# A change to a kernel

A Trainium2 kernel in Tile. Each change is traced through the code before it is run; then its result is given, and at the end why.

## The inputs

From the reference program:

~~~python
kernel_name = 'mk_rec_standalone_d1_rec_5a0562'
def setup_inputs(seed: int = 0):
    np.random.seed(seed)
    _w = jnp.asarray
    def _rec_inputs():
        import jax
        import jax.numpy as jnp
        _rk = jax.random.key(seed)
        r_x = -0.000520686 + 1.00062 * jax.random.normal(jax.random.fold_in(_rk, 1), (1024, 64, 16), jnp.float32)
        return r_x
    r_x = _rec_inputs()
    def _L0_rec_setup():
        import jax, jax.numpy as jnp
        import numpy as np
        B, F, E = (2048, 64, 16)
        CROSS = [128, 128, 128]
        def _cin_forward(x, Ws, bs, fc_w, fc_b, split_half=True):
            x0 = x
            h = x
            xs = []
            n = len(Ws)
            for i in range(n):
                z = jnp.einsum('bfe,bge->bfge', x0, h)
                Bn, f0, fh, e = z.shape
                z = z.reshape(Bn, f0 * fh, e)
                y = jnp.einsum('oc,bce->boe', Ws[i], z) + bs[i][None, :, None]
                if split_half and i != n - 1:
                    half = y.shape[1] // 2
                    x_i, h = (y[:, :half, :], y[:, half:, :])
                else:
                    x_i, h = (y, y)
                xs.append(x_i)
            pooled = jnp.sum(jnp.concatenate(xs, axis=1), axis=2)
            return pooled @ fc_w.T + fc_b
        key = jax.random.key(seed)
        ks = jax.random.split(key, 16)
        x = jax.random.normal(ks[0], (B, F, E), dtype=jnp.float32)
        prev = F
        ws, bs = ([], [])
        fc_in = 0
        for i, out_ch in enumerate(CROSS):
            in_ch = F * prev
            s = 1.0 / np.sqrt(in_ch)
            ws.append(jax.random.uniform(ks[1 + 2 * i], (out_ch, in_ch), jnp.float32, -s, s))
            bs.append(jax.random.uniform(ks[2 + 2 * i], (out_ch,), jnp.float32, -s, s))
            if i != len(CROSS) - 1:
                out_ch //= 2
            prev = out_ch
            fc_in += prev
        sfc = 1.0 / np.sqrt(fc_in)
        fc_w = jax.random.uniform(ks[10], (1, fc_in), jnp.float32, -sfc, sfc)
        fc_b = jax.random.uniform(ks[11], (1,), jnp.float32, -sfc, sfc)
        return {'x': x, 'W0': ws[0], 'b0': bs[0], 'W1': ws[1], 'b1': bs[1], 'W2': ws[2], 'b2': bs[2], 'fc_w': fc_w, 'fc_b': fc_b}
    _L0_rec_all = _L0_rec_setup()
    _L0_rec_in = {k: v for k, v in _L0_rec_all.items() if k in ('W0', 'b0', 'W1', 'b1', 'W2', 'b2', 'fc_w', 'fc_b', )}
    del _L0_rec_all
    return {
        "r_x": r_x,
        "L0_rec_W0": _L0_rec_in["W0"],
        "L0_rec_b0": _L0_rec_in["b0"],
        "L0_rec_W1": _L0_rec_in["W1"],
        "L0_rec_b1": _L0_rec_in["b1"],
        "L0_rec_W2": _L0_rec_in["W2"],
        "L0_rec_b2": _L0_rec_in["b2"],
        "L0_rec_fc_w": _L0_rec_in["fc_w"],
        "L0_rec_fc_b": _L0_rec_in["fc_b"],
    }
~~~

## The kernel

This version passes the check below.

~~~python
from contextlib import ExitStack
import concourse.bass as bass
import concourse.tile as tile
from concourse import mybir
from concourse._compat import with_exitstack
F32 = mybir.dt.float32
AF = mybir.ActivationFunctionType
ALU = mybir.AluOpType
AX = mybir.AxisListType
F = 64
E = 16
B = 1024
CB = 32
N = CB * E
H2 = N // 2
CUT = 24
NCH = B // CB
NI = 4
NJ = 4
NT = NI * NJ
XR = 128 + NI
EXT = 96
HEAD = [2, 3, 0, 1]
NF = len(HEAD)
KEPT = HEAD[-2:]
NV = 260
QS = 16.0
NZ = 14
SPAN = 31
NPAIR = NCH // 2 - 3
GROUPS = [(j, i) for j in range(2) for i in range(NI)]
LATE = 4
FIRST = 7
LAST = 6
ROWS = {**{g: g for g in range(7)}, "plain": 7}
@with_exitstack
def cin_kernel(ctx, tc, xra, xrb, xrd, wh, w0r, w1h, w2t, wx1, wx0, vec, lin, out):
    nc = tc.nc
    ctx.enter_context(tc.manual_schedule())
    const = ctx.enter_context(tc.tile_pool(name="const", bufs=1))
    xp = ctx.enter_context(tc.tile_pool(name="xp", bufs=3))
    sp = ctx.enter_context(tc.tile_pool(name="sp", bufs=2))
    ps = ctx.enter_context(tc.tile_pool(name="ps", bufs=2, space=bass.MemoryType.PSUM))
    dr = ctx.enter_context(tc.tile_pool(name="dr", bufs=1, space=bass.MemoryType.DRAM))
    halves = [slice(0, F), slice(F, 128)]
    turns = {"acc": [0, 1, 2, 3], "set": [4, 5], "y": [6, 7]}
    def bank(name, where, shape=(128, N)):
        if isinstance(where, str):
            n = turns[where].pop(0)
            turns[where].append(n)
        else:
            n = where
        return ps.tile(list(shape), F32, tag=f"bank{n}", name=name, bufs=1)
    def is_turned(k):
        return int(k > 0 and k % 2 == 0)
    def const_tile(name, shape):
        return const.tile(shape, F32, tag=name, name=name)
    blocks = [const_tile(f"z{n}", [128, NI, N]) for n in range(NZ)]
    vacant, left = list(range(NZ)), {}
    def take(uses=1):
        n = vacant.pop(0)
        left[n] = uses
        return n
    def used(n, times=1):
        left[n] -= times
        assert left[n] >= 0
        if left[n] == 0:
            vacant.append(n)
    def flat(n):
        return blocks[n].rearrange("p i n -> p (i n)")
    vs = const_tile("vs", [128, NV])
    fc2, bh1, bh2 = vs[:, 0:1], vs[:, 1:2], vs[0:64, 2:3]
    fcb, fcr = vs[:, 3:4], vs[:, 68:196]
    misc = bank("misc", "acc")
    zeros = nc.const_aps.tensor(0.0, [128, 128])
    for n in (128,) * 5 + (96,):
        nc.tensor.matmul(misc[:, 0:n], zeros, zeros[:, 0:n], start=True, stop=True)
    shift = const_tile("shift", [128, 96])
    nc.gpsimd.memset(shift, 0.0)
    for base in (0, 64, -64):
        nc.gpsimd.affine_select(
            out=shift, in_=shift, compare_op=ALU.not_equal, fill=1.0, base=base,
            pattern=[[-1, 96]], channel_multiplier=1,
        )
    ones = const_tile("ones", [128, 2])
    nc.gpsimd.memset(ones, 0.0)
    nc.gpsimd.memset(ones[0:64, 0:1], 1.0)
    nc.gpsimd.memset(ones[64:128, 1:2], 1.0)
    w_all = const_tile("w_all", [128, NT, 128])
    ws = const_tile("ws", [128, 4, 2 * NI, F])
    v1, v0, dh, dq, dqh = (const_tile(n, [128, F]) for n in ("v1", "v0", "dh", "dq", "dqh"))
    md2 = const_tile("md2", [128, 2, F])
    res = const_tile("res", [128, 128])
    snaps = [const_tile(f"snap{n}", [128, N]) for n in range(4)]
    uu = const_tile("uu", [128, 2, N])
    xas, xbs, xxs, xss, quads = {}, {}, {}, {}, {}
    def load_xa(c, at=slice(0, NI), queues=(nc.sync,)):
        if c not in xas or at.start == 0:
            xas[c] = xp.tile([128, NI, N], F32, tag="xa", name=f"xa_{c}")
        rows = 128 // len(queues)
        for n, queue in enumerate(queues):
            queue.dma_start(
                out=xas[c][rows * n : rows * (n + 1), at, :],
                in_=bass.AP(
                    tensor=xra.tensor, offset=c * XR * N + (at.start + rows * n) * N,
                    ap=[[N, rows], [1, (at.stop - at.start) * N]],
                ),
            )
    def quarter(c, j):
        xbs.setdefault(c, {})[j] = xp.tile([128, N], F32, tag="xb", name=f"xb_{c}_{j}", bufs=9)
        return xbs[c][j]
    def load_xb(c, *js):
        for j in js or range(NJ):
            nc.sync.dma_start(out=quarter(c, j), in_=xrb[c, :, j, :])
    def pair_tile(kept, name, k):
        if k not in kept:
            kept[k] = sp.tile([128, N], F32, tag=name, name=f"{name}_{k}")
        return kept[k]
    def load_xx(k):
        for n in range(2):
            nc.sync.dma_start(out=pair_tile(xxs, "xs", k)[halves[n]], in_=xra[2 * k + n, 0:F])
    def quarter_tile(g, m, tag):
        kept = quads.setdefault(g, {})
        kept[m] = sp.tile([128, N], F32, tag=tag, name=f"quad_{g}_{m}")
        return kept[m]
    def load_quarters(g, *parts, tags=("xx", "d")):
        for m in parts:
            nc.sync.dma_start(out=quarter_tile(g, m, tags[m // 2]), in_=xrd[ROWS[g], m])
    def load_turned(k):
        for n in range(2):
            nc.sync.dma_start(out=pair_tile(xss, "xs", k)[halves[1 - n]], in_=xra[2 * k + n, 0:F])
    def copy_x(c):
        k, x = c // 2, xas[c][:, 0, :]
        nc.scalar.copy(pair_tile(xxs, "xx", k)[halves[c % 2]], x[halves[c % 2]])
    def quad_bank(g, m):
        xbs["quad", g, m] = bank(f"quad_d_{g}_{m}", "y")
        nc.scalar.copy(xbs["quad", g, m], quads[g][m + 1])
    def quad_product(g, m):
        out = quads[g][2 + m // 2]
        nc.vector.tensor_tensor(out, xbs["quad", g, m], quads[g][m], ALU.mult)
    def quad_pair(when, g, m):
        at(when - 2.6, quad_bank, g, m)
        at(when, quad_product, g, m)
    def load_chunk(c):
        load_xa(c)
        load_xb(c)
    c0, c1, c2, c3 = HEAD
    w0b = take()
    w0t = blocks[w0b]
    w2b = [take(), take()]
    w2s = [flat(n) for n in w2b]
    w1b = take()
    w1s = flat(w1b)
    for i in range(NI):
        load_xa(c0, slice(i, i + 1), (nc.sync, nc.scalar) if i == 0 else (nc.sync,))
        nc.sync.dma_start(out=w0t[:, i, :], in_=wh if i == 0 else w0r[:, i - 1, :])
        if i == 0:
            load_xa(c1, slice(0, 1))
    load_xa(c1, slice(1, 4))
    nc.sync.dma_start(out=vs, in_=vec)
    w0s = [w0t[:, i, :].rearrange("p (j v g) -> p j v g", v=2, g=F) for i in range(NI)]
    xb_gps = [quarter("gps", n) for n in range(3)]
    for k in range(2):
        nc.sync.dma_start(out=w2s[k], in_=w2t[k])
    nc.sync.dma_start(out=w1s[:, 0 : 2 * N], in_=w1h[:, 0 : 2 * N])
    load_xa(c2)
    load_xb(c2, 0)
    nc.sync.dma_start(out=w1s[:, 2 * N :], in_=w1h[:, 2 * N :])
    load_xb(c2, 1, 2, 3)
    def shifted(c, j, tag):
        xbs.setdefault(c, {})[j] = bank(f"xp_{c}_{j}", tag)
    def shift_pair(c, js):
        for r, j in enumerate(js):
            for h in range(2):
                at = 4 * j + 3 + 16 * h
                nc.tensor.matmul(
                    xbs[c][j][halves[h]], shift[halves[r], at : at + F],
                    xas[c][halves[r], 0, :], start=True, stop=True,
                )
    w0p = bank("w0p", "set", (128, 2, NJ, F))
    for j, tag in ((1, "y"), (0, "acc"), (2, "set"), (3, "acc")):
        shifted(c0, j, tag)
    shift_pair(c0, (0, 1))
    shift_pair(c0, (2, 3))
    acc = const_tile("acc", [128, 2, NCH // 2, CB])
    hb = const_tile("hb", [128, NF // 2, N])
    accs, zs, ys = {}, {}, {}
    def new_acc(c, n=N, tag="acc"):
        accs[c] = bank(f"acc_{c}", tag, (128, n))
    def product(c, j, first=0, last=NI, engine=nc.vector, uses=1):
        if first == 0:
            zs[c, j] = take(uses)
        at = slice(first, last)
        engine.tensor_tensor(
            blocks[zs[c, j]][:, at, :], xas[c][:, at, :],
            xbs[c][j].unsqueeze(1).to_broadcast([128, last - first, N]), ALU.mult,
        )
    def half_contract(c, *js, last=None):
        for j in js:
            for i in range(NI):
                nc.tensor.matmul(
                    accs[c][halves[i % 2]], w_all[:, j * NI + i, 0:64], blocks[zs[c, j]][:, i, :],
                    start=(j == 0 and i < 2), stop=(j == last and i > 1),
                )
            used(zs[c, j])
    def half_contract_column(c, i, js):
        for j in js:
            for n in range(2):
                nc.tensor.matmul(
                    accs[c][halves[n]], w_all[:, j * NI + i, 0:64],
                    blocks[zs[c, j]][:, i, n * H2 : (n + 1) * H2],
                    start=(i == 0 and j == js[0]), stop=(i == NI - 1 and j == js[-1]),
                )
            if i == NI - 1:
                used(zs[c, j])
    def keep_h1(c):
        if c != c0:
            h, k = halves[c % 2], c // 2
            nc.scalar.activation(hb[h, k, :], accs[c][halves[0]], AF.Identity, bias=bh1[halves[0]])
            nc.scalar.copy(snaps[k][h], accs[c][halves[1]])
            return
        for n in range(2):
            nc.scalar.activation(
                hb[halves[c % 2], c // 2, n * H2 : (n + 1) * H2], accs[c][halves[n]],
                AF.Identity, bias=bh1[halves[n]],
            )
    def head_q_tile(k, j, i):
        t = j * NI + i
        for c in (2 * k, 2 * k + 1):
            nc.tensor.matmul(
                accs[c][halves[1 - c % 2]], w_all[:, t, 64:128], blocks[zs[c, j]][:, i, :],
                start=(t == 0), stop=False, skip_group_check=True,
            )
            used(zs[c, j])
    def factors(c):
        h, acc_c = halves[c % 2], accs[c]
        q = snaps[3][h]
        nc.scalar.activation(
            q, acc_c[64 - h.start : 128 - h.start], AF.Identity, scale=1.0 / QS
        )
        if c in HEAD:
            nc.vector.tensor_tensor(acc_c[h], acc_c[h], hb[h, c // 2, :], ALU.add)
            nc.vector.tensor_tensor(uu[h, 0, :], acc_c[h], q, ALU.mult)
            return
        nc.vector.scalar_tensor_tensor(uu[h, 0, :], acc_c[h], bh1[h], q, ALU.add, ALU.mult)
    def x_v0x(k, to=1):
        nc.vector.scalar_tensor_tensor(
            uu[:, to, :], ys[k], cx, (xss if k > 2 else xxs)[k], ALU.add, ALU.mult
        )
    def sums(k, rows=slice(0, 128), of=slice(0, 2), half=slice(0, CB), at=None):
        nc.vector.tensor_reduce(
            acc[rows, of, k, half],
            uu[rows, of if at is None else at, E * half.start : E * half.stop].rearrange("p k (b e) -> p k b e", e=E),
            AX.X,
            ALU.add,
        )
    def h1_weights(i):
        nc.vector.tensor_tensor(
            w_all[:, i:NT:NI, 0:64], w0s[i][:, :, 0, :], w0p[:, i % 2], ALU.add
        )
    def on_chip(c, j, n):
        nc.scalar.copy(xb_gps[n], xbs[c][j])
        xbs[c][j] = xb_gps[n]
    new_acc(c0, H2)
    shifted(c1, 0, "acc")
    shifted(c1, 3, "y")
    shift_pair(c1, (0, 3))
    nc.scalar.copy(w0p[:, 0], w0s[0][:, :, 1, :])
    h1_weights(0)
    on_chip(c0, 1, 0)
    for i in range(NI):
        for j in (0, 2, 3):
            product(c0, j, i, i + 1)
        product(c0, 1, i, i + 1, engine=nc.gpsimd)
        for n in ((1,), (2, 3), (), ())[i]:
            nc.scalar.copy(w0p[:, n % 2], w0s[n][:, :, 1, :])
            h1_weights(n)
        if i == 0:
            on_chip(c1, 3, 1)
        if i == 2:
            used(w0b)
            for j in (1, 2):
                shifted(c1, j, "y")
            shift_pair(c1, (1, 2))
            on_chip(c1, 2, 2)
        half_contract_column(c0, i, (1, 0, 2, 3) if i else (0, 2, 1, 3))
    new_acc(c1)
    load_xa(c3)
    load_xb(c3, 0, 3, 1, 2)
    fv2 = const_tile("fv2", [128, 32])
    nc.scalar.activation(fv2, fc2.to_broadcast([128, 32]), AF.Identity, scale=QS)
    keep_h1(c0)
    for j in (3, 2):
        product(c1, j, engine=nc.gpsimd)
    product(c1, 0, 0, 2)
    product(c1, 0, 2, 4)
    product(c1, 1)
    v2b = take()
    v2r = flat(v2b)[:, 0:1024].rearrange("p (n c) -> p n c", n=2)
    v2t = res[:, 0:F]
    for n in range(2):
        pv = bank(f"pv2_{n}", ("set", "y")[n])
        for k in range(4):
            nc.tensor.matmul(
                pv[32 * k : 32 * k + 32], fv2, w2s[n][:, k * 512 : (k + 1) * 512],
                start=True, stop=True,
                tile_position=(0, 32 * k),
            )
        nc.vector.transpose(v2r[:, n, :], pv)
        used(w2b[n])
        if n == 0:
            half_contract(c1, 0, 3)
    v2q = v2r.rearrange("p n (s r) -> p (n s) r", r=32)[:, :, 0]
    for h in range(2):
        at = slice(32 * h, 32 * h + 32)
        nc.vector.tensor_copy(v2t[halves[h], at], v2q[halves[h]])
        nc.scalar.copy(v2t[halves[1 - h], at], v2q[halves[h]])
    used(v2b)
    half_contract(c1, 1)
    mb = take()
    m_sb = blocks[mb]
    pms = [
        bank(f"pm_{m}", tag)
        for m, tag in enumerate(("acc", "set", "y", "y"))
    ]
    for m in (0, 1):
        for n in range(2):
            for h in range(2):
                nc.tensor.matmul(
                    pms[m + 2 * n][halves[h ^ n]], v2t[halves[h]],
                    w1s[halves[h], (2 * m + n) * N : (2 * m + n + 1) * N], start=True, stop=True,
                )
    used(w1b)
    cx = const_tile("cx", [128, 1])
    pcx = bank("pcx", "acc", (128, 1))
    for to in halves:
        nc.tensor.matmul(pcx[to], v2t[0:64], bh2, start=True, stop=True)
    half_contract(c1, 2, last=2)
    for m in (0, 2, 1, 3):
        nc.scalar.copy(m_sb[:, m, :], pms[m])
    md = dr.tile([EXT, EXT, F], F32, tag="md", name="md")
    row = EXT * F
    def m_ap(f1, f2, dims):
        return bass.AP(tensor=md.tensor, offset=md.offset + f1 * row + f2 * F, ap=dims)
    m_rows = m_sb.rearrange("p m c -> p (m c)")
    for half, queue in enumerate((nc.sync, nc.scalar)):
        queue.dma_start(
            out=m_ap(0, 32 * half, [[row, F], [1, 32 * F]]), in_=m_rows[halves[half]]
        )
    nc.sync.dma_start(out=m_ap(64, 32, [[row, 32], [1, 32 * F]]), in_=m_rows[64:96])
    nc.sync.dma_start(out=m_ap(32, 64, [[row, 32], [1, 32 * F]]), in_=m_rows[32:64])
    nc.sync.dma_start(out=m_ap(64, 64, [[row, 32], [1, 4 * F]]), in_=m_rows[0:32, 0 : 4 * F])
    nc.sync.dma_start(
        out=m_ap(64, 68, [[row, 4], [4 * F, 7], [1, 4 * F]]),
        in_=m_rows[0:4, 4 * F :].rearrange("p (k c) -> p k c", c=4 * F),
    )
    linear = const_tile("linear", [128, 384])
    nc.sync.dma_start(
        out=linear, in_=bass.AP(tensor=lin.tensor, offset=lin.offset, ap=[[0, 128], [1, 384]])
    )
    used(mb)
    xb2 = bank(f"xp_{c2}_{NJ - 1}", "set")
    nc.scalar.copy(xb2, xbs[c2][NJ - 1])
    xbs[c2][NJ - 1] = xb2
    for j in (0, 1):
        xb3 = bank(f"xp_{c3}_{j}", "y")
        nc.scalar.copy(xb3, xbs[c3][j])
        xbs[c3][j] = xb3
    nc.scalar.activation(cx, pcx, AF.Identity, scale=1.0 / QS)
    keep_h1(c1)
    for c in KEPT:
        copy_x(c)
    new_acc(c2)
    for j in range(NJ):
        product(c2, j, uses=1 + NI)
    product(c3, NJ - 1, engine=nc.gpsimd, uses=1 + NI)
    nc.gpsimd.tensor_tensor(
        ws[:, 0], w_all[:, 8:16, 0:64], w_all[:, 0:8, 0:64], ALU.subtract
    )
    half_contract(c2, *range(NJ), last=3)
    msb = take()
    ms = flat(msb).rearrange("p (v t g) -> p v t g", v=2, g=F)
    nc.gpsimd.memset(ms[halves[0], 1, NI - 1], 0.0)
    def skewed(f1, f2, dims):
        at = len(dims) - 2
        return m_ap(f1, f2, dims[:at] + [[row + F, F]] + dims[at:])
    queues = (nc.sync, nc.scalar)
    def read_columns(j, queue, half):
        n = NI - (j == half == 0)
        queue.dma_start(
            out=ms[halves[half], 1, j * NI : j * NI + n],
            in_=skewed(0, 16 * half + 4 * j + 3, [[row, n], [1, F]]),
        )
    def read_rows(js, queue, half):
        queue.dma_start(
            out=ms[halves[half], 0].rearrange("p (j i) g -> p j (i g)", i=NI)[:, js],
            in_=skewed(
                16 * half + 4 * js.start + 3, 0, [[4 * row, js.stop - js.start], [1, NI * F]]
            ),
        )
    for half, queue in enumerate(queues):
        read_rows(slice(0, 1), queue, half)
        read_columns(0, queue, half)
        read_rows(slice(1, NJ), queue, half)
        for j in range(1, NJ):
            read_columns(j, queue, half)
    new_acc(c3)
    for j in range(NJ - 1):
        product(c3, j, uses=1 + NI)
    keep_h1(c2)
    half_contract(c3, 0, 3, 1, 2, last=2)
    load_xa(4)
    load_xb(4, 3, 0, 1, 2)
    for n, (f1, f2) in enumerate(((0, 32), (32, 0))):
        nc.sync.dma_start(
            out=md2[:, n, :], in_=m_ap(f1, f2, [[0, 4], [row + F, 32], [1, F]])
        )
    def q_weights(j):
        at = slice(j * NI, (j + 1) * NI)
        nc.vector.tensor_tensor(w_all[:, at, 64:128], ms[:, 0, at], ms[:, 1, at], ALU.add)
    keep_h1(c3)
    def add_h1(k, h):
        nc.vector.tensor_tensor(hb[h, k, :], hb[h, k, :], snaps[k][h], ALU.add)
    add_h1(1, halves[1])
    for j in range(2):
        q_weights(j)
    cst = const_tile("cst", [128, 1])
    csl = const_tile("csl", [128, 2])
    turned = const_tile("turned", [128, 2])
    for n in range(2):
        nc.gpsimd.memset(turned[halves[n], n : n + 1], 0.0)
        nc.gpsimd.memset(turned[halves[n], 1 - n : 2 - n], 1.0)
    nc.gpsimd.memset(acc[:, 1, 1, CUT:], 0.0)
    ops = []
    def at(when, fn, *args, **flags):
        ops.append((when, len(ops), fn, args, flags))
    def zipped(when, *columns):
        for n, column in enumerate(columns):
            for m, job in enumerate(column):
                if job is not None:
                    at(when + m + n / len(columns), *job)
    def mm(out, w, rhs, start=False, stop=False):
        nc.tensor.matmul(out, w, rhs, start=start, stop=stop, skip_group_check=True)
    wxs = {}
    def load_wx(v, wx):
        wxs[v] = take()
        nc.sync.dma_start(out=flat(wxs[v]), in_=wx)
    def weigh(v, fc):
        w = flat(wxs[v]).rearrange("p (k c) -> p k c", c=F)
        nc.gpsimd.tensor_tensor(w, w, fc.unsqueeze(1).to_broadcast([128, 32, F]), ALU.mult)
    def add_up(v):
        w = flat(wxs[v]).rearrange("p (k c) -> p k c", c=F)
        nc.vector.tensor_reduce(shift[:, 32 * v : 32 * v + 32], w, AX.X, ALU.add)
        used(wxs[v])
    def place(v, out, scale):
        for m in range(2):
            for h in halves:
                nc.scalar.activation(
                    out[h, 32 * m : 32 * m + 32],
                    shift[halves[m], 32 * v : 32 * v + 32], AF.Identity, scale=scale,
                )
    def turn(to, of):
        for r in range(4):
            nc.scalar.copy(to[32 * r : 32 * r + 32], of[32 * (r ^ 1) : 32 * (r ^ 1) + 32])
    def second(c, j):
        out = bank(f"xp_{c}_{j}", "y")
        nc.scalar.copy(out, xbs[c][j])
        xbs[c][j] = out
    def plain_product(when, c, j):
        at(when - 2.6, second, c, j)
        at(when, product, c, j, uses=NI)
    def new_y(k, where):
        ys[k] = bank(f"y_{k}", where)
    def lane(v, x, outs, far, product, far_outs):
        return [
            [(out, v, x[0], *rest) for out, *rest in outs],
            [(out, v, x[1], cols, False) for out, cols, _ in outs],
            [(out, far, product, *rest) for out, *rest in far_outs],
        ]
    def run_lanes(lanes):
        turned = {"v1": (v1, md2[:, 1]), "v0": (v0, md2[:, 0])}
        for step in range(3):
            for n in range(2):
                for (row, _), jobs in sorted(lanes.items()):
                    if n >= len(jobs[step]):
                        continue
                    out, w, x, cols, start = jobs[step][n]
                    if isinstance(w, str):
                        w = turned[w][row % 2 ^ step]
                    r = slice(32 * row, 32 * row + 32)
                    mm(out, w[r], x[r, cols], start=start)
    everything = slice(0, N)
    def plain_extras():
        xl, xh, d = (quads["plain"][m] for m in range(3))
        lanes = {}
        for row, c in enumerate((0, 1, 4, 5)):
            h, q = c % 2, 1 - c % 2
            lanes[row, q] = lane(
                "v1", (xl, xh), [(accs[c][halves[q]], everything, False)],
                dq, d, [(accs[c][halves[q]], everything, False)],
            )
            lanes[row, h] = lane(
                "v0", (xl, xh), [(ys[c // 2][halves[h]], everything, True)],
                dh, d, [(accs[c][halves[h]], everything, c < 2)],
            )
        run_lanes(lanes)
    def contract(c, j, i, start=False):
        t, z = j * NI + i, blocks[zs[c, j]][:, i, :]
        start = start and t == 0
        for n in range(2):
            m = n ^ (c % 2)
            mm(accs[c][halves[n]], w_all[:, t, 64 * m : 64 * (m + 1)], z, start=start)
        used(zs[c, j])
    def contract_half(c, j, i, n):
        t = j * NI + i
        mm(
            accs[c][halves[n]], w_all[:, t, 64 * (1 - n) : 64 * (2 - n)],
            blocks[zs[c, j]][:, i, :],
        )
        used(zs[c, j], 0.5)
    def contract_all(when, c, start=False):
        for t in range(NT):
            at(when + t, contract, c, t // NI, t % NI, start)
    ROLES = {}
    def pair_bank(p, name):
        if name not in p:
            n = (p["k"] - 3) % 2
            if not ROLES:
                ROLES["even"] = [turns["acc"][m] for m in (0, 1)]
                ROLES["three"] = [*turns["set"], turns["acc"][2]]
                ROLES["odd"] = turns["acc"][3]
            c = (p["k"] - 3) // 2
            if name == "delta":
                where = ROLES["odd"] if n else ROLES["even"][1]
            elif name == "alpha":
                where = ROLES["three"][c % 3] if n else ROLES["even"][0]
            else:
                where = ROLES["three"][(c + 1 + n) % 3]
            p[name] = bank(f"{name}_{p['k']}", where)
        return p[name]
    def alpha(p):
        return pair_bank(p, "alpha")[p["A"]]
    def delta(p):
        return pair_bank(p, "delta")[p["O"]]
    def beta(p):
        return pair_bank(p, "alpha")[p["O"]]
    def gamma(p):
        return pair_bank(p, "gamma")[p["O"]]
    def spare(p):
        return pair_bank(p, "delta")[p["A"]]
    def w_job(p, out, w, t, name, start=False):
        j, i = t // NI % 2, t % NI
        b = p[name][j]
        mm(out(p), w[:, t], blocks[b][:, i, :], start=start)
        used(b)
    FIRST_ROW, SECOND_ROW = GROUPS[:NI], GROUPS[NI:]
    def w_run(p, out, w, name, start=False, at_t=0, order=GROUPS):
        return [
            (w_job, p, out, w, j * NI + i + at_t, name, start and n == 0)
            for n, (j, i) in enumerate(order)
        ]
    def p1_run(p, order, start=True):
        return w_run(p, alpha, wq_all, "X", start, order=order)
    def p7_run(p, order, start=True):
        return w_run(p, delta, s3, "T3", start, order=order)
    wh_all, wq_all = w_all[:, :, 0:64], w_all[:, :, 64:128]
    s1, s2, s3, s4 = (ws[:, n] for n in range(4))
    def w_product(p, c, j, name, uses, engine=nc.vector):
        p.setdefault(name, {})[j % 2] = b = take(uses)
        engine.tensor_tensor(
            blocks[b], xas[c], xbs[c][j].unsqueeze(1).to_broadcast([128, NI, N]), ALU.mult
        )
    def w_both(p, j):
        bank = xbs[p["b"]][j + 2]
        nc.vector.tensor_tensor(bank, bank, xbs[p["b"]][j], ALU.add)
        xbs[p["b"]][j] = bank
    def w_mix(p, j, out, in0, in1, first=0, last=NI):
        p.setdefault(out, {})
        if j not in p[out]:
            p[out][j] = p["X"][j] if j and p["k"] > 3 else take(9)
        o, x, y = p[out][j], p[in0][j], p[in1][j]
        if in1 == "B21" and j == p["k"] % 2 ^ 1:
            nc.gpsimd.dma_start(out=blocks[o], in_=blocks[y], accum_op=ALU.add)
            return
        nc.gpsimd.tensor_tensor(
            *(blocks[b][:, first:last] for b in (o, x, y)),
            ALU.subtract if in1 == "T3" else ALU.add,
        )
        if last < NI:
            return
        for b in (x, y):
            if b != o:
                used(b)
    def snap_p1(p):
        nc.scalar.copy(beta(p), alpha(p))
    def snap_u2(p):
        nc.scalar.activation(p["t"][p["O"]], alpha(p), AF.Identity, bias=bh1[p["A"]])
    def snap_p7(p):
        nc.scalar.copy(p["hs"][p["A"]], delta(p))
    def w_hb(p):
        to = p["hs"] if p["late"] else p["t"]
        nc.vector.scalar_tensor_tensor(
            to[p["A"]], alpha(p), bh1[p["A"]], p["hs"][p["A"]], ALU.add, ALU.add
        )
    def w_ha(p):
        rows = p["O"] if p["late"] else slice(0, 128)
        nc.vector.tensor_tensor(p["hs"][rows], p["delta"][rows], p["t"][rows], ALU.add)
    def snap_spare(p):
        nc.scalar.copy(hb[p["A"], 0, :], spare(p))
    def w_qb(p):
        nc.vector.tensor_tensor(alpha(p), alpha(p), hb[p["A"], 0, :], ALU.add)
    def w_uu(p):
        nc.vector.scalar_tensor_tensor(
            uu[:, 0], p["alpha"], 1.0 / QS, p["hs"], ALU.mult, ALU.mult
        )
    def make_pair(t, p, when, mixed):
        a, b = p["a"], p["b"]
        for when, c, j, name, uses in (
            (when[0], b, 2, "B22", 5), (when[1], b, 0, None, 0), (when[2], b, 0, "T3", 9),
            (when[3], a, 0, "X", 5), (when[4], b, 3, "B22", 5), (when[5], b, 1, None, 0),
            (when[6], b, 1, "T3", 9), (when[7], a, 1, "X", 13 if p["k"] > 3 else 5), (when[8], a, 2, "B21", 5),
            (when[9], a, 3, "B21", 5),
        ):
            if name is None:
                at(t + when, w_both, p, j)
                continue
            if name == "B21" and j == 2 and p["k"] == 3:
                at(t + when, w_product, p, c, j, name, uses, engine=nc.gpsimd)
                continue
            if name != "T3":
                ahead = 3.3 if p["k"] > 4 and name == "B22" and j == 2 else 2.7
                if p["k"] == 3 and name == "X" and j == 1:
                    ahead = 10.9
                at(t + when - ahead, second, c, j)
            at(t + when, w_product, p, c, j, name, uses)
        t2, t1, t4 = ("T2", "X", "T3"), ("T3", "B22", "T2"), ("T2", "T2", "B21")
        for when, j, names in zip(
            mixed, (0, 1, 1, 0, 1, 1, 0), (t2, (*t2, 0, 2), (*t2, 2), t1, t1, t4, t4)
        ):
            if names == t4 and j and p["k"] % 2:
                at(t + when - 1.5, w_mix, p, j, *names, 0, 2)
                names = (*t4, 2)
            at(t + when, w_mix, p, j, *names)
        at(t + 29, lambda: used(p["B21"][p["k"] % 2 ^ 1]))
    def p4_run(p):
        order = SECOND_ROW + FIRST_ROW if p["k"] % 2 else GROUPS
        return w_run(p, delta, wh_all, "T2", at_t=2 * NI, order=order)
    def first_fill(p):
        return p4_run(p)[-LATE : -LATE // 2]
    def second_fill(p):
        return p4_run(p)[-LATE // 2 :]
    def late_run(p, out=alpha, first=0, last=2 * NI):
        return w_run(p, out, s4, "B22", out is gamma)[first:last]
    def pair_lanes(lanes, r, n, tiles):
        xl, xh, da, db = tiles
        y, cols = ys[r["k"]], {"A": r["k"] % 2, "O": 1 - r["k"] % 2}
        b_main, b_other = (spare, alpha) if r["late"] else (alpha, spare)
        for chunk, side, main, other, own, there in (
            ("b", "A", b_main, b_other, 2 * n + 1, 2 * n), ("a", "O", beta, delta, 2 * n, 2 * n + 1),
        ):
            late = r["late"] and chunk == "b"
            lanes[own, cols[side]] = lane(
                "v1", (xl, xh), [(main(r), everything, late)],
                dqh if late else dq, da, [(main(r), everything, False)],
            )
            lanes[there, cols[side]] = lane(
                "v0", (xl, xh), [(y[r[side]], everything, True)],
                dh, db, [(other(r), everything, chunk == "b" and not late)],
            )
    def joint_extras(q, p):
        tiles, lanes = [quads[p["k"] // 2 - 2][m] for m in range(4)], {}
        for n, r in enumerate((q, p)):
            ys[r["k"]] = pair_bank(r, "y")
            pair_lanes(lanes, r, n, tiles)
        run_lanes(lanes)
    def window(t, p, a_column, o_column, p1, p7, u2):
        zipped(t, *(a_column, o_column)[:: -1 if p["k"] % 2 else 1])
        at(t + p1 - 0.4, snap_p1, p)
        at(t + p7 - 0.2, snap_p7, p)
        at(t + u2 - 0.4, snap_u2, p)
    def first_window(t, p, after, left):
        window(
            t, p,
            p1_run(p, GROUPS) + left[1][:2] + w_run(p, alpha, s2, "T2")
            + left[1][2:] + w_run(p, alpha, s1, "T3"),
            p7_run(p, GROUPS) + left[0][:2]
            + w_run(p, beta, wq_all, "B21", False, 2 * NI) + left[0][2:]
            + p1_run(after, FIRST_ROW) + p4_run(p)[:-LATE],
            8, 8, 18,
        )
    def a_leads(t, p, before, after):
        window(
            t, p,
            p1_run(p, SECOND_ROW, False) + first_fill(before) + w_run(p, alpha, s2, "T2")
            + second_fill(before)
            + w_run(p, alpha, s1, "T3") + p7_run(after, FIRST_ROW),
            p7_run(p, GROUPS) + late_run(before) + w_run(p, beta, wq_all, "B21", False, 2 * NI)
            + p4_run(p)[:-LATE],
            4, 8, 14,
        )
        at(t + 15.9, joint_extras, before, p)
        at(t + 24, snap_spare, p)
    def o_leads(t, p, before, after):
        cross = w_run(p, beta, wq_all, "B21", False, 2 * NI)
        lead = late_run(p, gamma, 0, NI) if after is None else p1_run(after, FIRST_ROW)
        window(
            t, p,
            p1_run(p, SECOND_ROW + FIRST_ROW) + first_fill(before) + w_run(p, alpha, s2, "T2")
            + second_fill(before) + w_run(p, alpha, s1, "T3"),
            p7_run(p, SECOND_ROW, False) + late_run(before)
            + cross[:-2] + lead[:2] + cross[-2:] + lead[2:] + p4_run(p)[:-LATE],
            8, 4, 18,
        )
    def end_pair(t, p, whens):
        hb_, ha, uu_, xv, add = whens
        at(t + hb_, w_hb, p)
        at(t + ha, w_ha, p)
        if p["late"]:
            at(t + uu_ - 0.05, w_qb, p)
        at(t + uu_, w_uu, p)
        at(t + xv, x_v0x, p["k"])
        at(t + add, sums, p["k"])
    def load_pair(t, p, b0, a0, b1, a1):
        a, b = p["a"], p["b"]
        at(t + b0, load_xa, b)
        at(t + b0, load_xb, b, 2, 0)
        at(t + a0, load_xa, a)
        at(t + a0, load_xb, a, 0)
        at(t + b1, load_xb, b, 3, 1)
        at(t + a1, load_xb, a, 1, 2, 3)
        early, k = p["k"] > 3, p["k"]
        if k == NCH // 2 - 1:
            at(t - 6, load_quarters, LAST, 3, 2, 1, 0)
            at(t + 1.2, load_turned, k)
            quad_pair(t + 17.5, LAST, 2)
            return
        g = (k - 3) // 2
        if not p["late"]:
            at(t + (25 if early else 11), load_quarters, g, 3, 2, 1, 0)
        at(t + 1.2, load_turned, k)
        quad_pair(t + (6.9 if p["late"] else 31 + 4.5 if early else 27), g, 0 if p["late"] else 2)
    def last_q_weights():
        q_weights(NJ - 1)
        used(msb)
    def w_sums(m):
        h, q = w_all[:, 8 * m : 8 * m + 8, 0:64], w_all[:, 8 * m : 8 * m + 8, 64:128]
        if m:
            nc.gpsimd.tensor_tensor(ws[:, 3], q, ws[:, 1], ALU.subtract)
            nc.gpsimd.tensor_tensor(dq, md2[:, 0, :], md2[:, 1, :], ALU.add)
            nc.gpsimd.tensor_tensor(dh, vs[:, 4:68], vs[:, 196:260], ALU.add)
            nc.gpsimd.tensor_tensor(dqh, dq, dh, ALU.subtract)
            nc.scalar.activation(ws[:, 1], ws[:, 1], AF.Identity, scale=-1.0)
            return
        nc.gpsimd.tensor_tensor(ws[:, 2], h, q, ALU.subtract)
        nc.gpsimd.tensor_tensor(ws[:, 1], ws[:, 0], q, ALU.add)
    for c in KEPT:
        at(-17, new_acc, c, tag="set")
    for m in range(NT):
        at(m - 16, head_q_tile, 0, m // NI, m % NI)
    at(-15, q_weights, 2)
    at(-14, last_q_weights)
    at(-16, w_sums, 0)
    at(-6.9, w_sums, 1)
    for j, when in enumerate((-12.3, -10.5, -6)):
        plain_product(when, 4, j)
    T0 = 33
    at(-7, load_chunk, 5)
    at(-6.7, load_wx, 0, wx0)
    at(-0.1, load_wx, 1, wx1)
    for when, c in ((-7, 4), (1, 5)):
        at(when, copy_x, c)
    for v, fc, mul, add, put in ((0, fcr[:, 0:64], 4, 16.6, 16.65), (1, fcr[:, 64:128], 5, 16.7, 16.75)):
        at(mul, weigh, v, fc)
        at(add, add_up, v)
        at(put, place, v, v1 if v else v0, QS if v else 1.0)
        at(put + 3, turn, md2[:, v], v1 if v else v0)
    for j in range(2):
        plain_product(-3 + 2.6 * j, 5, j)
    for when, c, j in ((-12, 4, 3), (-2, 5, 2), (-1, 5, 3)):
        at(when, product, c, j, engine=nc.gpsimd, uses=NI)
    for k in (0, 2):
        at(-0.6, new_y, k, "acc")
        at(27.5, x_v0x, k, k // 2)
        at(27.9, sums, k, slice(0, 128), slice(1, 2), slice(0, CB), slice(k // 2, k // 2 + 1))
    for c in (4, 5):
        at(-0.5, new_acc, c)
    contract_all(0, 4, start=True)
    for t in range(NT - 3):
        at(16 + t, contract, 5, t // NI, t % NI, True)
    at(8, load_quarters, "plain", 0, 1, tags=("xs",))
    at(8, quarter_tile, "plain", 2, "d")
    quad_pair(21, "plain", 0)
    at(27.1, plain_extras)
    for c in (0, 1):
        at(34.5, factors, c)
    at(34.6, sums, 0, slice(0, 128), slice(0, 1))
    for c, when in ((4, 15.5), (5, 21.4)):
        at(T0 + when, factors, c)
    at(T0 + 29.1, sums, 2, slice(0, 128), slice(0, 1))
    pairs = [
        {
            "k": k, "A": halves[k % 2], "O": halves[1 - k % 2],
            "b": 2 * k + k % 2, "a": 2 * k + 1 - k % 2,
            "hs": snaps[2 * (k % 2)], "t": snaps[3 - 2 * (k % 2)], "late": k % 2 == 0,
        }
        for k in range(3, 3 + NPAIR)
    ]
    for n, p in enumerate(pairs):
        t = T0 + SPAN * n
        q, after = pairs[n - 1], pairs[n + 1] if n + 1 < NPAIR else None
        if n == 0:
            load_pair(t, p, -39.9, -33.3, -39.8, -27)
            make_pair(
                t, p, (-23.4, -20.7, -20.4, -16.5, -17.2, -16.8, -15.8, -5.2, -13.5, 3),
                (-14, -5.1, -5, 7.2, 12.4, 17.6, 15.9),
            )
            first_window(
                t, p, after, [[(contract_half, 5, 3, i, h) for i in (1, 2, 3)] for h in range(2)]
            )
        else:
            load_pair(t, p, -34, -28, -27.8, -27.7)
            make_pair(
                t, p, (-21.4, -18.7, -18.4, -15.8, -12.2, -9.5, -6.1, -6.2 if n % 2 else -2, 1.6, 4.2),
                (-5, 1.6, 3.6, 7.2 if n % 2 else 0.2, 12.4, 18.6, 18.5 if n % 2 else 16.9),
            )
            (a_leads if n % 2 else o_leads)(t, p, q, after)
            if n % 2:
                end_pair(t, q, (0.7, 21.4, 21.5, 21.3, 36))
            else:
                end_pair(t, q, (0.7, 22.3, 22.4, 9.9, 36))
    NP = NCH // 2
    QP = NP // 4
    res = res.rearrange("p (k b) -> p k b", b=CB)
    outs = out.rearrange("(k h b) o -> h k (b o)", h=2, b=CB)
    po = []
    def pool(k0, k1, part=0, rows=ones, **flags):
        g, at = k0 // QP, slice(k0 % QP, (k1 - 1) % QP + 1)
        nc.tensor.matmul(
            po[0][32 * g : 32 * g + 2, at, :], rows, acc[:, part, k0:k1, :],
            tile_position=(0, 32 * g), skip_group_check=True, **flags,
        )
    def finish(k0, k1, queue):
        g, at = k0 // QP, slice(k0 % QP, (k1 - 1) % QP + 1)
        rows = slice(32 * g, 32 * g + 2)
        nc.scalar.activation(
            res[rows, at, :], po[0][rows, at, :], AF.Identity, bias=cst[rows]
        )
        queue.dma_start(out=outs[:, k0:k1, :], in_=res[rows, at, :])
    def linear_terms():
        for m, factor in enumerate((fcr, linear[:, 256:384])):
            terms = linear[:, 128 * m : 128 * m + 128]
            nc.gpsimd.tensor_tensor(terms, terms, factor, ALU.mult)
    def constants():
        total = csl[:, 0:1]
        nc.vector.tensor_reduce(total, linear[:, 0:256], AX.X, ALU.add)
        nc.scalar.activation(cst, total, AF.Identity, bias=fcb, scale=float(E))
        nc.scalar.activation(csl, cst.to_broadcast([128, 2]), AF.Identity, scale=1.0 / (128 * E))
    at(-15.4, add_h1, 0, slice(0, 128))
    at(-15.8, linear_terms)
    at(-13.8, constants)
    t, q = T0 + SPAN * NPAIR, pairs[-1]
    first, cuts = slice(0, CUT), (slice(0, E * CUT), slice(E * CUT, N))
    ends, hxs = [], []
    def new_ends():
        for n, cols in enumerate(cuts):
            ends.append(
                bank(f"q_{n}", (ROLES["three"][2], ROLES["odd"])[n], (128, cols.stop - cols.start))
            )
    def end_q(c, t, n):
        z = zs[c, t // NI]
        mm(
            ends[n][halves[1 - c % 2]], w_all[:, t, 64:128], blocks[z][:, t % NI, cuts[n]],
            start=(t == 0 and n == 0),
        )
        used(z, 0.5)
    def end_extras():
        hx = bank("hx", "y")
        hxs.append(hx)
        for k, where in ((q["k"], ROLES["three"][0]), (1, "y")):
            new_y(k, where)
        tiles, lanes = [quads[LAST][m] for m in range(4)], {}
        pair_lanes(lanes, q, 0, tiles)
        for c in (2, 3):
            h, o = c % 2, 1 - c % 2
            outs = [(ends[n][halves[o]], cuts[n], n == 1) for n in range(2)]
            lanes[c, o] = lane(
                "v1", tiles[:2], outs,
                dq, tiles[2], [(out, cols, False) for out, cols, _ in outs],
            )
            lanes[c, h] = lane(
                "v0", tiles[:2], [(ys[1][halves[h]], everything, True)],
                dh, tiles[2], [(hx[halves[h]], everything, True)],
            )
        run_lanes(lanes)
    def end_h():
        hx, h = hxs.pop(), hb[:, 1, :]
        nc.vector.tensor_tensor(h, hx, h, ALU.add)
        for n in range(2):
            nc.scalar.copy(snaps[3][halves[1 - n]], h[halves[n]])
    def end_uu(n):
        cols = cuts[n]
        nc.vector.scalar_tensor_tensor(
            uu[:, 0, cols], ends[n], 1.0 / QS, snaps[3][:, cols], ALU.mult, ALU.mult
        )
    def end_gamma():
        at_a = snaps[0][q["A"]]
        nc.scalar.copy(at_a, gamma(q))
        nc.vector.tensor_tensor(alpha(q), alpha(q), at_a, ALU.add)
    def quarters():
        return [(0, 1), (2, QP)] + [(n, n + QP) for n in range(QP, NP, QP)]
    def exchanged():
        return snaps[1][:, 0 : (NP - 3) * CB].rearrange("p (k b) -> p k b", b=CB)
    def exchange():
        for n in range(2):
            nc.scalar.copy(exchanged()[halves[n]], acc[halves[1 - n], 1, 3:NP, :])
    def add_parts():
        for k0, k1 in ((0, 1), (2, 3)):
            done = acc[:, :, k0:k1, :]
            nc.vector.tensor_tensor(done[:, 0], done[:, 0], done[:, 1], ALU.add)
        done = acc[:, 0, 3:NP, :]
        nc.vector.tensor_tensor(done, done, exchanged(), ALU.add)
        po.append(bank("po", ROLES["three"][0], (128, QP, CB)))
    def pools():
        for k in range(0, NP, QP):
            pool(k, k + QP, start=True, stop=k > 0)
        for m in quarters():
            finish(*m, nc.sync)
    for n in (2, 3):
        at(t - 34 + 6 * (n - 2), load_xa, n)
        at(t - 33.5 + 6 * (n - 2), load_xb, n)
    quad_pair(t - 3, LAST, 0)
    at(t - 11.9, load_xx, 1)
    for when, c, j in ((-21.4, 2, 0), (-18.6, 3, 0), (-15.8, 2, 1), (-12.2, 3, 1), (-6.1, 2, 2), (-4.2, 3, 2)):
        plain_product(t + when, c, j)
    for when, c in ((-5, 2), (0, 3)):
        at(t + when, product, c, NJ - 1, engine=nc.gpsimd, uses=NI)
    end_pair(t, q, (0.7, 12.5, 12.9, 9.5, 13.4))
    at(t + 12.2, end_gamma)
    at(t - 0.1, new_ends)
    zipped(
        t,
        [(end_q, 3, m, 0) for m in range(FIRST)] + p4_run(q)[-LATE:]
        + [(end_q, 3, m, 0) for m in range(FIRST, NT)],
        [(end_q, 2, m, 0) for m in range(FIRST)] + late_run(q, first=NI)
        + [(end_q, 2, m, 0) for m in range(FIRST, NT)],
    )
    at(t + 6.9, end_extras)
    at(t + 9.9, end_h)
    at(t + 13.9, exchange)
    at(t + 13.6, x_v0x, 1)
    at(t + 13.7, sums, 1, of=slice(0, 1), at=slice(1, 2))
    t += 23
    at(t - 8, add_parts)
    at(t - 0.2, end_uu, 0)
    at(t - 0.1, sums, 1, of=slice(1, 2), half=first, at=slice(0, 1))
    zipped(
        t,
        *[[(end_q, c, m, 1) for m in range(NT)] for c in (3, 2)]
    )
    at(t + 8, pools)
    for when, n, fn, args, flags in sorted(ops, key=lambda op: op[:2]):
        fn(*args, **flags)
    last = cuts[1]
    end_uu(1)
    pool(1, 2, 1, rows=turned, start=False, stop=True)
    pl = bank("pl", ROLES["three"][1], (2, N - E * CUT))
    nc.tensor.matmul(pl, ones, uu[:, 1, last], start=True, stop=False)
    nc.tensor.matmul(
        pl, csl, nc.const_aps.tensor(1.0, [128, N - E * CUT]), start=False, stop=False
    )
    nc.tensor.matmul(pl, turned, uu[:, 0, last], start=False, stop=True)
    nc.scalar.activation(res[0:2, 1], po[0][0:2, 1], AF.Identity, bias=cst[0:2])
    nc.sync.dma_start(out=outs[:, 1, first], in_=res[0:2, 1, first])
    rl = hb[0:2, 0, 0 : CB - CUT]
    nc.vector.tensor_reduce(rl, pl.rearrange("p (b e) -> p b e", e=E), AX.X, ALU.add)
    nc.sync.dma_start(out=outs[:, 1, CUT:], in_=rl)
def kernel(r_x, L0_rec_W0, L0_rec_b0, L0_rec_W1, L0_rec_b1, L0_rec_W2, L0_rec_b2, L0_rec_fc_w, L0_rec_fc_b):
    import numpy as np
    import concourse.bacc as bacc
    from concourse.bass_utils import run_bass_kernel_spmd as run
    p = np.arange(128)[:, None]
    t = np.arange(NT)[None, :]
    f = (p % F + t % NI) % F
    g = (p % F + 16 * (p // F) + 4 * (t // NI) + 3) % F
    x = np.asarray(r_x).reshape(NCH, CB, F, E).transpose(0, 2, 1, 3).reshape(NCH, F, N)
    xra = x[:, np.arange(XR) % F]
    xrb = x[:, g[:, ::NI]]
    four = 6 + 4 * np.arange(6)[:, None] + np.array([0, 1, 3, 2])
    four = np.concatenate([four, [[30, 31, 2, 3], [0, 1, 4, 5]]])
    xrd = np.stack([
        x[four[:, turn], half : half + 32].reshape(-1, 128, N)
        for turn in ([0, 1, 2, 3], [1, 0, 3, 2]) for half in (0, 32)
    ], axis=1)
    w0 = np.asarray(L0_rec_W0).reshape(128, F, F)
    w1 = np.asarray(L0_rec_W1).reshape(128, F, F)
    w2 = np.asarray(L0_rec_W2).reshape(128, F, F)
    w0p = np.stack([w0[64:, f, g], w0[64:, g, f]]).transpose(2, 3, 0, 1)
    d = np.arange(F // 2)
    w0p[:F, NI - 1, 1] = 0
    w0p = w0p.reshape(128, NJ, NI, 2 * F).transpose(0, 2, 1, 3).reshape(128, NI, N)
    w1q = w1[64:].reshape(64, 2, 2, 16 * F)
    w1q = np.stack([w1q[:, :, 0], w1q[:, ::-1, 1]], axis=2).transpose(1, 0, 2, 3)
    w1q = w1q.reshape(128, 2, 2, N).transpose(0, 2, 1, 3).reshape(128, 32 * F)
    b0, b1, b2 = (np.asarray(b) for b in (L0_rec_b0, L0_rec_b1, L0_rec_b2))
    fc = np.asarray(L0_rec_fc_w)[0]
    vec = np.concatenate([
        np.stack([
            fc[128:], np.tile(b0[64:], 2), np.tile(b1[64:], 2),
            np.full(128, np.asarray(L0_rec_fc_b)[0]),
        ], axis=1),
        np.tile(w0[64:, d, d + 32].T, (4, 1)),
        np.tile(fc[:128], (128, 1)),
        np.tile(w0[64:, d + 32, d].T, (4, 1)),
    ], axis=1)
    def summed(w):
        return w.reshape(w.shape[0], F, 2, 32).transpose(2, 1, 3, 0).reshape(128, -1)
    ins = {
        "xra": xra,
        "xrb": xrb,
        "xrd": xrd,
        "wh": w0p[:, 0],
        "w0r": w0p[:, 1:],
        "w1h": w1q,
        "w2t": w2.reshape(128, 2, 2, 16, 2, 32).transpose(2, 0, 1, 4, 3, 5).reshape(2, 128, 32 * F),
        "wx1": summed(w1[:64]),
        "wx0": summed(w0[:64]),
        "vec": vec,
        "lin": np.concatenate([b0[:64], b1[:64], b2, fc[128:]]),
    }
    nc = bacc.Bacc("TRN2", target_bir_lowering=False, num_devices=1)
    arrays, args = {}, []
    for name, a in ins.items():
        a = np.ascontiguousarray(a)
        arrays[f"in_{name}"] = a
        args.append(nc.dram_tensor(f"in_{name}", a.shape, mybir.dt.from_np(a.dtype), kind="ExternalInput").ap())
    o = nc.dram_tensor("out_0", (B, 1), F32, kind="ExternalOutput").ap()
    with tile.TileContext(nc) as tc:
        cin_kernel(tc, *args, o)
    r = run(nc, [arrays], core_ids=[0])
    return r.results[0]["out_0"]
~~~

## The check

Each version is built for the chip and then run in the instruction-level simulator with its race detector on. The run must end, and the outputs must be finite and agree with the reference within bounds. A version can fail by a data race, a semaphore race, a deadlock, NaN or inf, wrong values, a read of memory that it has not written, or a refusal by the build. The simulator fills memory that was never written with NaN and refuses most reads of bytes that still belong to an earlier tile. Tile gives a tile its slot at its first write; tiles of one tag take their slots in the order in which the code first writes them, while other ready work may be reordered; a deadlock over slots is found when the kernel is built.

## Change 1, to the kernel above

~~~diff
--- before.py
+++ after.py
@@ -773,7 +773,7 @@
         at(mul, weigh, v, fc)
         at(add, add_up, v)
         at(put, place, v, v1 if v else v0, QS if v else 1.0)
-        at(put + 3, turn, md2[:, v], v1 if v else v0)
+        at(put + 0.01, turn, md2[:, v], v1 if v else v0)
     for j in range(2):
         plain_product(-3 + 2.6 * j, 5, j)
     for when, c, j in ((-12, 4, 3), (-2, 5, 2), (-1, 5, 3)):
@@ -789,7 +789,7 @@
         at(16 + t, contract, 5, t // NI, t % NI, True)
     at(8, load_quarters, "plain", 0, 1, tags=("xs",))
     at(8, quarter_tile, "plain", 2, "d")
-    quad_pair(21, "plain", 0)
+    quad_pair(16.5, "plain", 0)
     at(27.1, plain_extras)
     for c in (0, 1):
         at(34.5, factors, c)
~~~

### Trace

1. The diff, hunk by hunk.
   - Hunk 1 moves `turn` from `put + 3` to `put + 0.01`: v=0 goes from 19.65 to 16.66, and v=1 from 19.75 to 16.76. It touches `md2[:, v]`, `v0` and `v1` on ScalarE.
   - Hunk 2 moves `quad_pair(21, "plain", 0)` to 16.5. `quad_bank` goes from 18.4 to 13.9, and `quad_product` from 21 to 16.5. It touches the "y" rotation (tags bank6 and bank7), `quads["plain"]` parts 0 and 1 as inputs, and part 2 as output.

2. Hunk 1: does `turn` read a tile before it is filled? `add_up` runs at 16.6 and 16.7, and `place` at 16.65 and 16.75. Each `place` writes all four 64x32 pieces of `v0` or `v1`, and `turn` follows it in the sorted list. Both are ScalarE work, and Tile tracks the read after write.

3. Does the earlier write of `md2` destroy something still needed? The original `md2` is read by `w_sums(1)` at -6.9 (`dq = md2[:, 0] + md2[:, 1]`). The next reader is `run_lanes`, from `plain_extras` at 27.1, which wants the turned contents. No reader lies between 16.66 and 19.75, so this hunk closes.

4. Hunk 2, inputs: parts 0 and 1 are loaded at 8 and part 2's tile is created at 8, all before 13.9. `quad_bank` copies `quads[g][1]`. `quad_product` writes `quads[g][2]` from the bank and `quads[g][0]`: one PSUM input, one SBUF input and an SBUF output, legal on VectorE. The names exist in time.

5. Which bank does `quad_bank` take now? `turns["y"]` holds two numbers, and `bank` pops the front and appends it, so consecutive requests alternate. For the first pair t=33, k=3, a=6, b=7, and the requests from `make_pair` are:
   - `second(7, 2)` at 33-23.4-2.7 = 6.9.
   - `second(7, 3)` at 33-17.2-2.7 = 13.1.
   - `second(6, 0)` at 33-16.5-2.7 = 13.8.
   - `second(6, 1)` at 33-5.2-10.9 = 16.9.

   The old quad request at 18.4 came fifth; the new one at 13.9 comes fourth. With s0 and s1 for the two banks, the new order is (7,2) s0, (7,3) s1, (6,0) s0, quad s1, (6,1) s0. The quad tile therefore follows (7,3) in one bank, whichever of 6 and 7 that is.

6. Is (7,3) finished by then? Its accesses are:
   - the `B22` product of j=3 at 33-17.2 = 15.8;
   - `w_both(p, 1)` at 33-16.8 = 16.2, where `bank = xbs[p["b"]][j + 2]` is rewritten in place and kept as `xbs[p["b"]][j]`;
   - the `T3` product of j=1 at 33-15.8 = 17.2, which reads that same bank.

   The last access is at 17.2, on VectorE. With `bufs=1`, the first write of the quad tile cannot have the slot until that access releases it.

7. Is this only a delay? In the original order (6,1) at 16.9 also took s1 before the `T3` product of 17.2. There the ScalarE copy simply waited, because the consumer of (6,1) is at 27.8 and no VectorE work up to 17.2 needed that copy. The quad then took s0 from (6,0), whose product is at 16.5, before 18.4.

8. In the new order, who consumes the quad bank? `quad_product` is a VectorE instruction at 16.5, ahead of the `T3` product at 17.2 on the same engine. The chain is:
   - `quad_product` (VectorE, 16.5) needs `quad_bank` (ScalarE, 13.9).
   - `quad_bank` needs the slot of (7,3).
   - That slot needs the `T3` product (VectorE, 17.2).
   - The `T3` product stands behind `quad_product` in VectorE's order.

   The PSUM page of the Trainium skill gives ScalarE and VectorE queues as strict FIFO, so once emitted in this order the `T3` product cannot overtake.

9. Could the scheduler hoist the `T3` product? The kernel enters `tc.manual_schedule()` and issues `ops` sorted by time, which reads as keeping written order per engine. The body of that call is not printed. As dataflow alone there is no cycle, so a hoist is the one escape. A second knot agrees with the first: the ScalarE jobs after 13.9, `place` at 16.65 among them, queue behind the blocked copy.

10. Remaining places: (6,1) on s0 at 16.9 waits only for the `X` product of (6,0) at 16.5, which also sits behind `quad_product`. The later `y` requests, from 33.3 on, follow the same count of five, so parity is restored after 16.9.

11. Weighing: the `turn` move is harmless. The quad move closes a ring of ScalarE copy, VectorE multiply and slot release. It arises from fixed orders rather than timing, so the forecast is a deadlock over the slot of bank 6 or 7, found at build.

Verdict before the run: it deadlocks (chance of passing: 6 in 100).

### Result

The version deadlocked.

~~~text
DeadlockException: Deadlock detected!
Tile quad_d_plain_0_566 (needed by I-567, InstTensorCopy from kernel.py::137) is waiting for a slot of tag 'bank7' of pool 'ps' (bufs=1); all of that tag's slots are held by xp_7_3_562.
Tile xs_3_669 (needed by I-670, InstDMACopy from kernel.py::131) is waiting for a slot of tag 'xs' of pool 'sp' (bufs=2); all of that tag's slots are held by quad_plain_0_544, quad_plain_1_546.
If the tiles on a line above must be live at the same time, raise bufs= for their tag or give some of them another tag.
  line 1037, in kernel: with tile.TileContext(nc) as tc:
~~~

## Why change 1 failed

Another version passed the same check. Against the failing version:

~~~diff
--- before.py
+++ after.py
@@ -490,6 +490,9 @@
                     r = slice(32 * row, 32 * row + 32)
                     mm(out, w[r], x[r, cols], start=start)
     everything = slice(0, N)
+    def plain_d():
+        xl, xh, d = (quads["plain"][m] for m in range(3))
+        nc.gpsimd.tensor_tensor(d, xl, xh, ALU.mult)
     def plain_extras():
         xl, xh, d = (quads["plain"][m] for m in range(3))
         lanes = {}
@@ -789,7 +792,7 @@
         at(16 + t, contract, 5, t // NI, t % NI, True)
     at(8, load_quarters, "plain", 0, 1, tags=("xs",))
     at(8, quarter_tile, "plain", 2, "d")
-    quad_pair(16.5, "plain", 0)
+    at(19, plain_d)
     at(27.1, plain_extras)
     for c in (0, 1):
         at(34.5, factors, c)
~~~

`quad_pair(16.5, "plain", 0)` issues `quad_bank` at 13.9 and `quad_product` at 16.5. "y" requests alternate over two one-slot tags: (7,2) at 6.9, (7,3) at 13.1, (6,0) at 13.8, then the quad at 13.9. The quad thus follows (7,3), and the message confirms it: `quad_d_plain_0_566` waits for `bank7`, held by `xp_7_3_562`.

That tile is read last by the `T3` product of j=1 at 33 - 15.8 = 17.2, because `w_both` at 16.2 makes it `xbs[p["b"]][j]`. `quad_product`, at 16.5, precedes that product on VectorE and needs the copy that needs the slot. Hence the ring: copy, slot, `T3` product, `quad_product`, copy. The deciding rule is the stated Tile one, a slot at the first write with `bufs=1`, together with the written order of the sorted `ops`.

The message's second line follows: `load_turned(3)` at 34.2 needs an `xs` slot, and both are held by the quads that the stuck product and `plain_extras` read.

At 21 the product stood after 17.2, and the quad came fifth, behind (6,0), read at 16.5.

The repair's `plain_d` with `at(19, plain_d)` multiplies the same two SBUF tiles on GpSimd and asks for no bank. That cures the ring.

On a chip. The build stops while the instructions are being ordered, so no program exists and nothing reaches a chip.

The trace in hindsight. The forecast was right, by the right cause. Step 5 decided it with the request count, and step 8 closed the ring; the result names the same two tiles and settles the bank as 7.

Step 9 is false in "A second knot agrees with the first". `place` at 16.65 does queue behind the blocked copy, but the `T3` product at 17.2 needs none of it: each `place` follows its own `add_up`, and the `add_up` at 16.7 writes other columns of `shift` than the `place` at 16.65 reads. It is a consequence, not another ring. Step 9 also rested on the unprinted body of `manual_schedule`; the result settles that the scheduler did not hoist the `T3` product. The tie at 16.5 in step 10 holds, since the quad's op was appended earlier.

To carry over. When a job that takes a bank from an alternating one-slot rotation is moved earlier under `tc.manual_schedule()`, recount the requests and find the last reader of the tile it now follows; its own consumer must not be written ahead of that reader on the same engine.
